# A change to a kernel

A Trainium2 kernel in raw Bass. Each change is traced through the code before it is run; then its result is given, and at the end why.

## The inputs

From the reference program:

~~~python
kernel_name = 'mk_decoder_postln_d1_seqx_r8_305cf8'
~~~

The reference program's inputs, by name, type and shape:

~~~text
x: float32 [2, 512, 128]
ctx_1024: float32 [2, 154, 128]
L0_attn_Wq: float32 [128, 128]
L0_attn_Wk: float32 [128, 128]
L0_attn_Wv: float32 [128, 128]
L0_attn_Wo: float32 [128, 128]
L0_attn_bo: float32 [128]
L0_xattn_Wq: float32 [128, 128]
L0_xattn_bq: float32 [128]
L0_xattn_Wk: float32 [128, 128]
L0_xattn_bk: float32 [128]
L0_xattn_Wv: float32 [128, 128]
L0_xattn_bv: float32 [128]
L0_xattn_Wo: float32 [128, 128]
L0_xattn_bo: float32 [128]
L0_ffn_gate_w: float32 [15, 128]
L0_ffn_fc1_w: float32 [15, 256, 128]
L0_ffn_fc1_b: float32 [15, 256]
L0_ffn_geglu_mult: float32 [15, 128]
L0_ffn_fc2_w: float32 [15, 128, 128]
L0_ffn_fc2_b: float32 [15, 128]
L0_ffn_s_fc1_w: float32 [512, 128]
L0_ffn_s_fc1_b: float32 [512]
L0_ffn_s_geglu_mult: float32 [256]
L0_ffn_s_fc2_w: float32 [128, 256]
L0_ffn_s_fc2_b: float32 [128]
~~~

## The kernel

This version passes the check below. Parts that the changes do not touch are left out, as marked.

~~~python
from contextlib import ExitStack
import concourse.bass as bass
from concourse import mybir
F32 = mybir.dt.float32
F32R = mybir.dt.float32r
BF16 = mybir.dt.bfloat16
ALU = mybir.AluOpType
ACT = mybir.ActivationFunctionType
AX = mybir.AxisListType
P = 128
D = 128
B, N = 2, 512
NT = B * N // P
TPB = N // P
H, DH = 16, 8
NS = 154
C2 = NS - P
QA = N - NS
QB0 = QA - 2 * P
QB = P - QB0
G = 4
E = 15
U = 17
LNEPS = 1e-5
EPS = 1e-6
NEG = -1e10
PAD = -3e38
SCALE = DH ** -0.5
UPL = 4
R = 4
WSPLIT = P
HK = [0,3,6,1,2,3,6,2,3,6]
XA, XB, XC, XD, XE, XF, XG, XH, XI = 5, 8, 1, 14, 0, 5, 8, 9, 1
LAG = 3
assert QB == C2 and QB0 + QB == P and U == 1 + UPL * 4
def build(nc, x, xT, ctxT, wA, boA, wqs, wks, bqs, bks, wv, bv, wo, wop, boX, gateT, w1T, b1, mult,
          w2T, b2, comb_dram, out):
    with ExitStack() as ctx:
        def sb(name, shape, dt=F32):
            return ctx.enter_context(nc.sbuf_tensor(name, shape, dt))
        def sem(name):
            return ctx.enter_context(nc.semaphore(name))
        bank = [ctx.enter_context(nc.psum_tensor(f"bank{i}", [P, 512], F32)) for i in range(8)]
        ident = sb("ident", [P, P])
        ident16 = sb("ident16", [P, P], BF16)
        identr = sb("identr", [P, P], F32R)
        headmask = sb("headmask", [P, P])
        selD = sb("selD", [P, P])
        maskf = sb("maskf", [P, 2, P])
        maskS = sb("maskS", [P, P], BF16)
        maskT = sb("maskT", [P, P], BF16)
        lomask = sb("lomask", [P, 2])
        mcol = sb("mcol", [P, 1])
        x_sb = sb("x_sb", [P, NT, D])
        xT_sb = sb("xT_sb", [P, NT * P])
        wA_sb = sb("wA_sb", [P, 4 * D])
        ctx_sb = sb("ctx_sb", [P, B * NS])
        bo_bc = sb("bo_bc", [P, 3, D])
        wqs_sb = sb("wqs_sb", [P, G, P])
        wks_sb = sb("wks_sb", [P, G, P])
        bqk_sb = sb("bqk_sb", [P, 2, G])
        wv_sb = sb("wv_sb", [P, D])
        wo_sb = sb("wo_sb", [P, D])
        wop_sb = sb("wop_sb", [P, G, D])
        gate_sb = sb("gate_sb", [P, 16])
        w1_sb = sb("w1_sb", [P, U, 2 * P])
        b1_sb = sb("b1_sb", [P, U, 2])
        mult_sb = sb("mult_sb", [P, U])
        w2_sb = sb("w2_sb", [P, U, D])
        b2_sb = sb("b2_sb", [16, D])
        ek = sb("ek", [P, 4, 2, P])
        ksb = sb("ksb", [P, NT, P])
        vsb = sb("vsb", [P, NT, P + 1])
        eq = sb("eq", [P, B, N])
        qT = sb("qT", [P, B, N])
        bd = sb("bd", [P, B, P + H])
        rden = sb("rden", [P, 4, 2, H])
        osb = sb("osb", [P, 4, 2, P])
        oT = sb("oT", [P, 2, 4, P])
        xb = sb("xb", [P, NT, D])
        y = sb("y", [P, NT, D])
        st = sb("st", [P, NT, 6])
        mv = sb("mv", [P, NT, 2])
        lnv = sb("lnv", [P, NT])
        rstd = sb("rstd", [P, NT])
        x1 = sb("x1", [P, NT, D])
        x1b = osb[:].rearrange("p i t d -> p (i t) d")
        epsc = sb("epsc", [P, 1])
        vx = sb("vx", [P, B, 2, D])
        va = sb("va", [P, B, 2, H, 32])
        mvT = sb("mvT", [P, B])
        mv_bc = sb("mv_bc", [P, B, P])
        mv_t2 = sb("mv_t2", [P, B, P])
        cb = sb("cb", [P, B, D])
        fullk = sb("fullk", [P, G, B * NS])
        fullq = fullk
        stacks = sb("stacks", [P, 2, G, B * NS], F32R)
        hisk = sb("hisk", [P, G, B * NS], F32R)
        hisq = hisk
        ks = stacks[:, 0, :, :]
        qs = stacks[:, 1, :, :]
        x1T = sb("x1T", [P, B, NS])
        mA = sb("mA", [P, B, H])
        mB = sb("mB", [P, B, H])
        mmA = sb("mmA", [P, G, P])
        mmB = sb("mmB", [P, G, P])
        pT1 = sb("pT1", [P, B, H, NS])
        pT2 = sb("pT2", [P, B, H, C2])
        oraw = sb("oraw", [P, B, G, NS])
        rdx = fullk[:].rearrange("p g (b n) -> p (g b n)", b=B).rearrange("p (b g n) -> p b g n", b=B, g=G)
        on = sb("on", [P, B, G, 2 * P])
        st2 = sb("st2", [P, NT, 6])
        mv2 = sb("mv2", [P, NT, 2])
        lnv2 = sb("lnv2", [P, NT])
        rstd2 = sb("rstd2", [P, NT])
        y2 = x_sb
        x2 = xb
        x2hi = sb("x2hi", [P, B, N], F32R)
        x2lo = sb("x2lo", [P, B, N], F32R)
        ghi = sb("ghi", [P, 16], F32R)
        glo = sb("glo", [P, 16], F32R)
        LG = E + 5
        lg = sb("lg", [P, NT, LG])
# ... lines 124 to 164 left out
        S = {n: sem(n) for n in names}
        slot_filled = [[sem(f"slot_filled{s}{j}") for j in range(UPL)] for s in range(B)]
        block = ctx.enter_context(nc.Block())
        PAIRS = [(2, 3), (6, 7), (0, 1), (4, 5)]
        POS = {t: 2 * i + j for i, pr in enumerate(PAIRS) for j, t in enumerate(pr)}
        NUMBANK = [4, 5, 0, 1]
        KSTBANK = [7, 2, 3, 6]
        WOBANK = [6, 7]
        ORDER2 = [0, 1, 4, 5, 2, 3, 6, 7]
        HALF = [ORDER2[0:4], ORDER2[4:8]]
        X2BANK = [7, 7]
        WOXBANK = [1, 5]
        OUTBANK = [4, 5]
        WALK = [(0, 7, False), (7, 15, True), (15, 22, False), (22, 30, True), (30, 2 * U, False)]
        def walk(engine, item, after={}):
            for n0, n1, loop in WALK:
                if not loop:
                    for n in range(n0, n1):
                        item(n, n // U, n % U, n)
                        for step in after.get(n, ()):
                            step()
                else:
                    with engine.Fori(0, (n1 - n0) // UPL) as i:
                        for j in range(UPL):
                            item(UPL * i + (n0 + j), n0 // U, UPL * i + (n0 + j - U * (n0 // U)), n0 + j)
        def hooks(*steps):
            after = {}
            for n, step in steps:
                after.setdefault(n, []).append(step)
            return after
        def PE_AFTER(wo_x, attended_x2, router, comb_transposes, y_transposes):
            return hooks((HK[0], lambda: wo_x(1)), (HK[1], attended_x2), (HK[2], lambda: router(1)),
                         (15, lambda: comb_transposes(1)), (20, lambda: y_transposes(0)))
        def back(n, s, u, k):
            if isinstance(n, int):
                return n - k, (n - k) // U, (n - k) % U
            return n - k, s, u - k
        def slot(k):
            return k // G, k % G
# ... lines 204 to 243 left out
        def _(pe):
# ... lines 245 to 263 left out
            def kstack(g):
                mm(bank[KSTBANK[g]][:, 0:B * NS], wks_sb[:, g, :], ctx_sb[:], start=True, stop=True).then_inc(S["kst_mm"], 1)
# ... lines 266 to 277 left out
            def num(i):
                b = PAIRS[i][0] // TPB
                pe.wait_ge(S["q_ready"], b + 1)
                pe.wait_ge(S["bdk_ready"], b + 1)
                if i == 2:
                    pe.wait_ge(S["bdk_ready"], B)
                if i < 2:
                    pe.wait_ge(S["q_ready"], i + 1)
                for j, t in enumerate(PAIRS[i]):
                    r = mm(bank[NUMBANK[i]][:, j * 256:j * 256 + P + H], qT[:, b, (t % TPB) * P:(t % TPB + 1) * P],
                           bd[:, b, :], start=True, stop=True)
                r.then_inc(S["num_mm"], 1)
            def o_transposes(i):
                pe.wait_ge(S["o_ready"], i + 1)
                if i == 0:
                    pe.wait_ge(S["c_ident"], 1)
                    pe.wait_ge(S["kst_full"], 2)
                if i == 2:
                    pe.wait_ge(S["kst_full"], 3)
                for j in range(2):
                    c = (i % 2) * 2 + j
                    r = nc.tensor.transpose(bank[2 + i // 2][:, c * P:(c + 1) * P], osb[:, i, j, :], ident[:])
                if i % 2:
                    r.then_inc(S["oT_mm"], 1)
            def wo_a(h):
                pe.wait_ge(S["oT_ready"], h + 1)
                if h == 0:
                    pe.wait_ge(S["kst_full"], 4)
                else:
                    pe.wait_ge(S["cb_ready"], 1)
                for c in range(4):
                    r = mm(bank[WOBANK[h]][:, c * P:(c + 1) * P], oT[:, h, c, :], wA_sb[:, 3 * D:4 * D], start=True, stop=True)
                r.then_inc(S["wo_mm"], 1)
# ... lines 311 to 316 left out
            for b in range(B):
                mm(bank[7][:, b:b + 1], vx[:, b, 0, :], mcol[:], start=True, stop=False)
                i = mm(bank[7][:, b:b + 1], vx[0:C2, b, 1, :], mcol[0:C2, :], start=False, stop=True)
            i.then_inc(S["mean_mm"], 1)
            o_transposes(1)
# ... lines 322 to 348 left out
            def scores(n):
# ... lines 350 to 354 left out
                for j in range(2):
                    v, g = slot(2 * c + j)
                    rows = slice(32 * v, 32 * v + 32)
                    mm(bk[:, j * NS:(j + 1) * NS], qs[rows, g, q0 + QB:q0 + NS], ks[rows, g, q0:q0 + NS],
                       start=(j == 0), stop=False, skip_group_check=True, tile_position=(32 * v, 0))
                for j in range(2):
                    v, g = slot(2 * c + j)
                    rows = slice(32 * v, 32 * v + 32)
                    b0 = 2 * NS + j * C2
                    mm(bk[0:QB, b0:b0 + C2], qs[rows, g, q0:q0 + QB], ks[rows, g, q0:q0 + C2],
                       start=False, stop=False, skip_group_check=True, tile_position=(32 * v, 0))
                mm(bk[0:QB, 2 * NS:2 * NS + 2 * C2].rearrange("p (h n) -> p h n", h=2), ident16[0:QB, 0:QB],
                   maskS[0:QB, 0:C2].unsqueeze(1).broadcast_to([QB, 2, C2]), start=False, stop=False, skip_group_check=True)
                mm(bk[:, 0:2 * NS].rearrange("p (h n) -> p h n", h=2)[:, :, C2:NS], ident16[:],
                   maskS[:].unsqueeze(1).broadcast_to([P, 2, P]), start=False, stop=True, skip_group_check=True)\
                    .then_inc(S["s_mm"], 1)
            def max_transposes(b):
                pe.wait_ge(S["mlo_ready"], 2 * (b + 1))
                if b:
                    pe.wait_ge(S["lg_ready"], 1)
                    pe.wait_ge(S["x2lo_ready"], 1)
                for g in range(G):
                    o = bank[6 + g // 2][:, (g % 2) * NS:(g % 2 + 1) * NS]
                    nc.tensor.transpose(o[:, 0:QB], mmB[0:QB, g, :], ident[0:QB, 0:QB])
                    r = nc.tensor.transpose(o[:, QB:NS], mmA[:, g, :], ident[:])
                r.then_inc(S["mt_mm"], 1)
            def scores_T(n):
# ... lines 382 to 387 left out
                for j in range(2):
                    v, g = slot(2 * c + j)
                    rows = slice(32 * v, 32 * v + 32)
                    mm(bk[:, j * NS:(j + 1) * NS], ks[rows, g, q0:q0 + P], qs[rows, g, q0:q0 + NS],
                       start=(j == 0), stop=False, skip_group_check=True, tile_position=(32 * v, 0))
                for j in range(2):
                    v, g = slot(2 * c + j)
                    rows = slice(32 * v, 32 * v + 32)
                    b0 = 2 * NS + j * C2
                    mm(bk[0:C2, b0:b0 + C2], ks[rows, g, q0 + P:q0 + NS], qs[rows, g, q0 + P:q0 + NS],
                       start=False, stop=False, skip_group_check=True, tile_position=(32 * v, 0))
                mm(bk[0:C2, 2 * NS:2 * NS + 2 * C2].rearrange("p (h n) -> p h n", h=2), ident16[0:C2, 0:C2],
                   maskT[0:C2, 0:C2].unsqueeze(1).broadcast_to([C2, 2, C2]), start=False, stop=False, skip_group_check=True)
                mm(bk[:, 0:2 * NS].rearrange("p (h n) -> p h n", h=2)[:, :, 0:P], ident16[:],
                   maskT[:].unsqueeze(1).broadcast_to([P, 2, P]), start=False, stop=True, skip_group_check=True)\
                    .then_inc(S["sT_mm"], 1)
            def pv(b, u):
                pe.wait_ge(S["p_ready"], 2 * (8 * b + 2 * u + 2))
                pe.wait_ge(S["va_ready"], 1 + 2 * B)
                if b == 1 and u == 0:
                    pe.wait_ge(S["oraw_ready"], 2)
                o = bank[4 + u // 2][:, (u % 2) * NS:(u % 2 + 1) * NS]
                for w in range(G):
                    k = G * u + w
                    mm(o[32 * w:32 * w + 32, :], va[:, b, 0, k, :], pT1[:, b, k, :], start=(u % 2 == 0), stop=False,
                       skip_group_check=True, tile_position=(0, 32 * w))
                for w in range(G):
                    k = G * u + w
                    r = mm(o[32 * w:32 * w + 32, P:NS], va[0:C2, b, 1, k, :], pT2[0:C2, b, k, :], start=False, stop=True,
                           skip_group_check=True, tile_position=(0, 32 * w))
                r.then_inc(S["pv_mm"], 1)
            def den_bc(b):
                pe.wait_ge(S["c_selD"], 1)
                for hf in range(2):
                    pe.wait_ge(S["oraw_ready"], 2 * b + hf + 1)
                    pe.wait_ge(S["cT_ready"], 1)
                    if b:
                        pe.wait_ge(S["rln_ready"], 2)
                    mm(bank[6 + hf][:, 0:2 * NS], selD[:], oraw[:, b, 2 * hf:2 * hf + 2, :].rearrange("p u n -> p (u n)"),
                       start=True, stop=True).then_inc(S["db_mm"], 1)
            def wo_x(b):
                pe.wait_ge(S["on_ready"], 2 * (b + 1))
                pe.wait_ge(S["ld_wop"], 16)
                pe.wait_ge(S["m_ready"], 32)
                if b:
                    pe.wait_ge(S["oraw_ready"], 4)
                for j in range(2):
                    o = bank[WOXBANK[b]][:, j * P:(j + 1) * P]
                    if j == 0:
                        mm(o, mv_t2[:, b, :], wo_sb[:], start=True, stop=False)
                    for u in range(G):
                        r = mm(o, on[:, b, u, j * P:(j + 1) * P], wop_sb[:, u, :], start=(u == 0 and j == 1),
                               stop=(u == G - 1))
                r.then_inc(S["wox_mm"], 1)
            def x2_transposes(s, part):
                if s:
                    pe.wait_ge(S["rln_ready"], 4)
                for c in (2 * part, 2 * part + 1):
                    pe.wait_ge(S["x2_ready"], 4 * s + c + 1)
                    r = nc.tensor.transpose(bank[X2BANK[s]][:, c * P:(c + 1) * P], x2[:, HALF[s][c], :], ident[:])
                if part:
                    r.then_inc(S["x2T_mm"], 1)
            def router(s):
                pe.wait_ge(S["x2hi_ready"], s + 1)
                pe.wait_ge(S["x2lo_ready"], s + 1)
                pe.wait_ge(S["g_lo"], 1)
                if s:
                    pe.wait_ge(S["rln_ready"], 4)
                for c in range(TPB):
                    o = bank[6][:, c * 16:(c + 1) * 16]
                    q = slice(c * P, (c + 1) * P)
                    mm(o, x2hi[:, s, q], ghi[:], start=True, stop=False)
                    mm(o, x2hi[:, s, q], glo[:], start=False, stop=False)
                    r = mm(o, x2lo[:, s, q], ghi[:], start=False, stop=True)
                r.then_inc(S["lg_mm"], 1)
            def comb_transposes(s):
                pe.wait_ge(S["comb_ready"], s + 1)
                if s == 0:
                    pe.wait_ge(S["qm_ready"], 4)
                for c in range(TPB):
                    r = nc.tensor.transpose(bank[7][0:16, c * P:(c + 1) * P], comb[:, s * TPB + c, :], ident[:])
                r.then_inc(S["cT_mm"], 1)
            for n in range(9):
                scores(n)
            max_transposes(0)
            scores(9)
            for c in range(8):
                scores_T(c)
                if c < 6:
                    scores(10 + c)
                if c >= 3 and c % 2:
                    pv(0, (c - 3) // 2)
                if c == XA:
                    pe.wait_ge(S["qm_ready"], 2)
                    x2_transposes(0, 0)
                    x2_transposes(0, 1)
                if c == XB:
                    router(0)
            if XB == 8:
                router(0)
            max_transposes(1)
            for c in range(8):
                scores_T(8 + c)
                if c == XC:
                    comb_transposes(0)
                if c == 1:
                    pv(0, 3)
                if c == 3:
                    den_bc(0)
                if c == 6:
                    wo_x(0)
                if c >= 3 and c % 2:
                    pv(1, (c - 3) // 2)
            pv(1, 3)
            den_bc(1)
            def fc1(n, s, r):
                pe.wait_ge(S["w1hi_ready"], n + 1)
                pe.wait_ge(S["w1lo_ready"], n + 1)
                pe.wait_ge(S["w1glo_ready"], n + 1)
                for part, (c, signal) in enumerate(((slice(P, 2 * P), "g_mm"), (slice(0, P), "h_mm"))):
                    bk = bank[2 * part + r % 2]
                    if r >= 2:
                        pe.wait_ge(S["gelu_done" if part == 0 else "a_ready"], n - 1)
                    mm(bk[:], w1hi[:, r % R, c], x2hi[:, s, :], start=True, stop=False)
                    mm(bk[:], w1hi[:, r % R, c], x2lo[:, s, :], start=False, stop=False)
                    mm(bk[:], w1lo[:, r % R, c], x2hi[:, s, :], start=False, stop=True).then_inc(S[signal], 1)
            def fc2(n, s, r, last=False):
                pe.wait_ge(S["w2lo_ready"], n + 1)
                pe.wait_ge(S["alo_ready"], n + 1)
                o = bank[OUTBANK[s]][:]
                mm(o, w2hi[:, r % R, :], ahi[:, r % R, :], start=False, stop=False, skip_group_check=True)
                mm(o, w2hi[:, r % R, :], alo[:, r % R, :], start=False, stop=False, skip_group_check=True)
                i = mm(o, w2lo[:, r % R, :], ahi[:, r % R, :], start=False, stop=last, skip_group_check=True)
                i.then_inc(S["fc2_mm"], 1)
            def residual(s):
                mm(bank[OUTBANK[s]][:], identr[:], x2hi[:, s, :], start=True, stop=False, skip_group_check=True)
                mm(bank[OUTBANK[s]][:], identr[:], x2lo[:, s, :], start=False, stop=False, skip_group_check=True)
            def gated_bias(s):
                pe.wait_ge(S["cT_ready"], s + 1)
                pe.wait_ge(S["ld_small"], 48)
                mm(bank[OUTBANK[s]][:], b2_sb[:], combT[:, s, :], start=False, stop=False, skip_group_check=True)
            def y_transposes(s):
                pe.wait_ge(S[f"yT{s}_ready"], 1)
                for k in range(TPB):
                    r = nc.tensor.transpose(bank[6 + s][:, k * P:(k + 1) * P], yT[:, s, k * P:(k + 1) * P], ident[:])
                r.then_inc(S["yt_mm"], 1)
            def ffn_item(n, s, u, r):
                if isinstance(n, int) and n % U == 0 and n:
                    pe.wait_ge(S["y2_ready"], 2)
                    residual(1)
                    gated_bias(1)
                fc1(n, s, r)
                if r >= LAG:
                    m, ms, _ = back(n, s, u, LAG)
                    fc2(m, ms, r - LAG, last=isinstance(m, int) and m == U - 1)
            def attended_x2():
                x2_transposes(1, 0)
                x2_transposes(1, 1)
            pe.wait_ge(S["c_ident16"], 2)
            residual(0)
            gated_bias(0)
            pe.wait_ge(S["p_ready"], 32)
            pe.wait_ge(S["y2_ready"], 1)
            walk(pe, ffn_item, PE_AFTER(wo_x, attended_x2, router, comb_transposes, y_transposes))
            for m in range(2 * U - LAG, 2 * U):
                fc2(m, 1, m, last=(m == 2 * U - 1))
            y_transposes(1)
        @block.gpsimd
        def _(pool):
            pool.memset(vsb[:, :, P:P + 1], 1.0).then_inc(S["c_misc"], 1)
            pool.memset(mcol[:], 1.0 / NS).then_inc(S["c_misc"], 1)
            pool.memset(epsc[:], LNEPS).then_inc(S["c_misc"], 1)
            pool.memset(headmask[:], 1.0).then_inc(S["c_headmask"], 1)
            pool.memset(ident[:], 0.0).then_inc(S["c_zero"], 1)
            pool.wait_ge(S["c_headmask"], 1)
            hm = headmask[:].rearrange("p (h d) -> p h d", d=DH)
            pool.affine_select(out=hm, in_=hm, compare_op=ALU.is_ge, fill=0.0, base=0,
                               pattern=[[-DH, H], [0, DH]], channel_multiplier=1).then_inc(S["c_headmask"], 1)
            pool.wait_ge(S["c_headmask"], 2)
            pool.affine_select(out=hm, in_=hm, compare_op=ALU.is_ge, fill=0.0, base=DH - 1,
                               pattern=[[DH, H], [0, DH]], channel_multiplier=-1).then_inc(S["c_headmask"], 1)
            pool.wait_ge(S["c_zero"], 1)
            pool.affine_select(out=ident[:], in_=ident[:], compare_op=ALU.not_equal, fill=1.0, base=0,
                               pattern=[[-1, P]], channel_multiplier=1).then_inc(S["c_ident"], 1)
            pool.memset(mv_t2[:], 0.0).then_inc(S["c_mvt0"], 1)
            pool.wait_ge(S["ld_x"], 16)
            pool.wait_ge(S["ld_bias"], 80)
            for t0, t1 in PAIRS:
                pool.tensor_tensor(xb[:, t0:t1 + 1, :], x_sb[:, t0:t1 + 1, :],
                                   bo_bc[:, 0:1, :].broadcast_to([P, 2, D]), ALU.add).then_inc(S["xb_ready"], 1)
            pool.memset(maskf[:], 0.0).then_inc(S["c_maskf"], 1)
            pool.memset(selD[:], 0.0).then_inc(S["c_selD0"], 1)
            pool.wait_ge(S["c_maskf"], 1)
            pool.affine_select(out=maskf[:, 0, :], in_=maskf[:, 0, :], compare_op=ALU.is_ge, fill=NEG, base=0,
                               pattern=[[-1, P]], channel_multiplier=1).then_inc(S["c_maskf"], 1)
            pool.affine_select(out=maskf[:, 1, :], in_=maskf[:, 1, :], compare_op=ALU.is_ge, fill=NEG, base=0,
                               pattern=[[1, P]], channel_multiplier=-1).then_inc(S["c_maskf"], 1)
            pool.wait_ge(S["c_selD0"], 1)
            sd = selD[:].rearrange("p (w c) -> p w c", c=32)
            pool.affine_select(out=sd, in_=sd, compare_op=ALU.not_equal, fill=1.0, base=-DH,
# ... lines 588 to 616 left out
            def w1lo_stage(n, u, r):
                pool.wait_ge(S["w1hi_ready"], n + 1)
                pool.tensor_tensor(w1lo[:, r % R, 0:WSPLIT], w1_sb[:, bass.ds(u, 1), 0:WSPLIT].rearrange("p a n -> p (a n)"),
                                   w1hi[:, r % R, 0:WSPLIT].bitcast(F32), ALU.subtract).then_inc(S["w1lo_ready"], 1)
# ... lines 621 to 643 left out
        def _(dve):
# ... lines 645 to 672 left out
            def kfull(g):
                dve.wait_ge(S["kst_mm"], g + 1)
                dve.tensor_scalar(fullk[:, g, :], bank[KSTBANK[g]][:, 0:B * NS], bqk_sb[:, 1, g:g + 1], None, add_)                    .then_inc(S["kst_full"], 1)
            def normalise(i):
                dve.wait_ge(S["num_mm"], i + 1)
                o = bank[NUMBANK[i]][:].rearrange("p (t n) -> p t n", t=2)
                dve.tensor_scalar(rden[:, i, :, :], o[:, :, P:P + H], EPS, None, add_).then_inc(S["den_ready"], 1)
                dve.wait_ge(S["den_ready"], i + 1)
                dve.reciprocal(rden[:, i, :, :], rden[:, i, :, :]).then_inc(S["rden_ready"], 1)
                dve.wait_ge(S["rden_ready"], i + 1)
                dve.tensor_tensor(osb[:, i, :, :].rearrange("p t (h d) -> p t h d", h=H),
                                  o[:, :, 0:P].rearrange("p t (h d) -> p t h d", h=H),
                                  rden[:, i, :, :].unsqueeze(3).broadcast_to([P, 2, H, DH]), mul_).then_inc(S["o_ready"], 1)
# ... lines 686 to 701 left out
            def stats(src, st_, mv_, tiles, n0, s_st, s_mv):
                for t in tiles:
                    dve.bn_stats(st_[:, t, :], src(t)).then_inc(S[s_st], 1)
                for n, t in enumerate(tiles):
                    dve.wait_ge(S[s_st], n0 + n + 1)
                    dve.bn_aggr(mv_[:, t, :], st_[:, t, :]).then_inc(S[s_mv], 1)
            def apply(dst, src, mv_, rs, tiles, signal):
                for t in tiles:
                    dve.tensor_scalar(dst[:, t, :], src(t), mv_[:, t, 0:1], rs[:, t:t + 1], sub_, mul_).then_inc(S[signal], 1)
            def first_norm(h):
                dve.wait_ge(S["wo_mm"], h + 1)
                for q in range(2):
                    i = 2 * h + q
                    t = PAIRS[i][0]
                    dve.wait_ge(S["xb_ready"], i + 1)
                    dve.tensor_tensor(y[:, t:t + 2, :], bank[WOBANK[h]][:, q * 256:(q + 1) * 256].rearrange("p (t d) -> p t d", t=2),
                                      xb[:, t:t + 2, :], add_).then_inc(S["y_ready"], 1)
                dve.wait_ge(S["y_ready"], 2 * h + 2)
                stats(lambda t: y[:, t, :], st, mv, PAIRS[2 * h] + PAIRS[2 * h + 1], 4 * h, "st_done", "mv_ready")
            def first_apply(h):
                dve.wait_ge(S["rstd_ready"], h + 1)
                apply(x1, lambda t: y[:, t, :], mv, rstd, PAIRS[2 * h] + PAIRS[2 * h + 1], "x1_ready")
# ... lines 724 to 740 left out
            def maxima(n):
                b, c = divmod(n, 8)
                bk = bank[n % 2]
                dve.wait_ge(S["s_mm"], n + 1)
                dve.tensor_reduce(mA[:, b, 2 * c:2 * c + 2], bk[:, 0:2 * NS].rearrange("p (h n) -> p h n", h=2), AX.X, ALU.max)                    .then_inc(S["m_ready"], 1)
                dve.tensor_reduce(mB[0:QB, b, 2 * c:2 * c + 2], bk[0:QB, 2 * NS:2 * NS + 2 * C2].rearrange("p (h n) -> p h n", h=2),
                                  AX.X, ALU.max).then_inc(S["m_ready"], 1)
# ... lines 748 to 767 left out
            def second_norm(tiles, n0):
                stats(lambda t: y2[:, t, :], st2, mv2, tiles, n0, "st2_done", "mv2_ready")
            def second_apply(tiles, n):
                dve.wait_ge(S["rstd2_ready"], n)
                apply(x2, lambda t: y2[:, t, :], mv2, rstd2, tiles, "x2_ready")
            def w1glo_stage(n, u, r):
                dve.wait_ge(S["w1hi_ready"], n + 1)
                dve.tensor_tensor(w1lo[:, r % R, WSPLIT:], w1_sb[:, bass.ds(u, 1), WSPLIT:].rearrange("p a n -> p (a n)"),
                                  w1hi[:, r % R, WSPLIT:].bitcast(F32), sub_).then_inc(S["w1glo_ready"], 1)
            def b1g_stage(n, u, r):
                dve.tensor_copy(b1g[:, r % R:r % R + 1], b1_sb[:, bass.ds(u, 1), 1:2].rearrange("p a b -> p (a b)"))\
                    .then_inc(S["b1g_ready"], 1)
            def w2lo_stage(n, u, r):
                dve.wait_ge(S["w2hi_ready"], n + 1)
                dve.scalar_tensor_tensor(out=w2lo[:, r % R, :], in0=w2_sb[:, bass.ds(u, 1), :].rearrange("p a n -> p (a n)"),
                                         scalar=mult_sb[:, bass.ds(u, 1)], in1=w2hi[:, r % R, :].bitcast(F32), op0=mul_, op1=sub_)\
                    .then_inc(S["w2lo_ready"], 1)
            def o_normalise(b):
                dve.wait_ge(S["c_on0"], 1)
                for hf in range(2):
                    dve.wait_ge(S["rdx_ready"], 2 * b + hf + 1)
                    dve.tensor_tensor(on[:, b, 2 * hf:2 * hf + 2, QB0:2 * P], oraw[:, b, 2 * hf:2 * hf + 2, :],
                                      rdx[:, b, 2 * hf:2 * hf + 2, :], mul_).then_inc(S["on_ready"], 1)
            def attended(b, apply_=True):
                dve.wait_ge(S["wox_mm"], b + 1)
                dve.wait_ge(S["x1b_ready"], 2 * b + 2)
                t = b * TPB + 2
                dve.tensor_tensor(y2[:, t:t + 2, :], bank[WOXBANK[b]][:, 0:2 * P].rearrange("p (t d) -> p t d", t=2), x1b[:, t:t + 2, :], add_)                    .then_inc(S["y2_ready"], 1)
                dve.wait_ge(S["y2_ready"], b + 1)
                second_norm((t, t + 1), 4 + 2 * b)
                if apply_:
                    second_apply((t, t + 1), 2 + b)
            def x2_split(b):
                dve.wait_ge(S["x2hi_ready"], b + 1)
                dve.tensor_tensor(x2lo[:, b, :], bank[X2BANK[b]][:], x2hi[:, b, :].bitcast(F32), sub_).then_inc(S["x2lo_ready"], 1)
            def gates_logits(b):
                T = slice(b * TPB, (b + 1) * TPB)
                dve.wait_ge(S["lg_mm"], b + 1)
                dve.wait_ge(S["c_lg0"], 2)
                dve.tensor_copy(lg[:, T, 0:E], bank[6][:, 0:TPB * 16].rearrange("p (t e) -> p t e", e=16)[:, :, 0:E])                    .then_inc(S["lg_ready"], 1)
            def gates(b):
                T = slice(b * TPB, (b + 1) * TPB)
                dve.wait_ge(S["lg_ready"], b + 1)
                for t in range(b * TPB, (b + 1) * TPB):
                    dve.max(top[:, t, :], lg[:, t, 0:E]).then_inc(S["top_ready"], 1)
                dve.wait_ge(S["top_ready"], TPB * (b + 1))
                dve.tensor_copy(vals[:, T, 0:3], top[:, T, 0:3]).then_inc(S["vals_ready"], 1)
                dve.tensor_tensor(dl[:, T, :], lg[:, T, 0:E], top[:, T, 0:1].broadcast_to([P, TPB, E]), sub_).then_inc(S["dl_ready"], 1)
                dve.wait_ge(S["vals_ready"], b + 1)
                for t in range(b * TPB, (b + 1) * TPB):
                    dve.match_replace(rep[:, t, :], vals[:, t, :], lg[:, t, :], PAD).then_inc(S["rep_ready"], 1)
                dve.wait_ge(S["rep_ready"], TPB * (b + 1))
                dve.tensor_tensor(sel[:, T, :], rep[:, T, 0:E], lg[:, T, 0:E], ALU.not_equal).then_inc(S["sel_ready"], 1)
                dve.wait_ge(S["el_ready"], b + 1)
                dve.wait_ge(S["sel_ready"], b + 1)
                dve.tensor_tensor(em[:, T, :], el[:, T, :], sel[:, T, :], mul_).then_inc(S["em_ready"], 1)
                dve.tensor_reduce(zs[:, T], el[:, T, :], AX.X, add_).then_inc(S["zs_ready"], 1)
                dve.wait_ge(S["em_ready"], b + 1)
                dve.tensor_reduce(s3[:, T], em[:, T, :], AX.X, add_).then_inc(S["s3_ready"], 1)
                dve.wait_ge(S["s3_ready"], b + 1)
                dve.wait_ge(S["zs_ready"], b + 1)
                dve.scalar_tensor_tensor(out=dn[:, T], in0=zs[:, T], scalar=1e-20, in1=s3[:, T], op0=mul_, op1=add_)                    .then_inc(S["dn_ready"], 1)
                dve.wait_ge(S["dn_ready"], b + 1)
                dve.reciprocal(rd[:, T], dn[:, T]).then_inc(S["rd_ready"], 1)
                dve.wait_ge(S["rd_ready"], b + 1)
                dve.wait_ge(S["c_comb0"], 1)
                dve.tensor_tensor(comb[:, T, 0:E], em[:, T, :], rd[:, T].unsqueeze(2).broadcast_to([P, TPB, E]), mul_)                    .then_inc(S["comb_ready"], 1)
            for n in range(8):
                maxima(n)
                if n == 4:
                    dve.wait_ge(S["ld_gate"], 16)
                    dve.wait_ge(S["c_gate0"], 1)
                    dve.tensor_copy(ghi[:], gate_sb[:]).then_inc(S["g_hi"], 1)
                    dve.wait_ge(S["g_hi"], 1)
                    dve.tensor_tensor(glo[:], gate_sb[:], ghi[:].bitcast(F32), sub_).then_inc(S["g_lo"], 1)
                    dve.tensor_copy(identr[:], ident[:]).then_inc(S["c_ident16"], 1)
            maxima_split(0, 0)
            maxima(8)
            maxima_split(0, 1)
            for n in range(9, 16):
                maxima(n)
                if n == 9:
                    dve.wait_ge(S["y2a_ready"], 4)
                    second_norm((0, 1, 4, 5), 0)
                if n == 10:
                    second_apply((0, 1, 4, 5), 1)
                if n == XD:
                    x2_split(0)
            maxima_split(1, 0)
            if XE == 0:
                gates_logits(0)
            maxima_split(1, 1)
            if XE == 1:
                gates_logits(0)
            gates(0)
            dve.wait_ge(S["ld_small"], 48)
            dve.wait_ge(S["ld_w1"], 16)
            dve.wait_ge(S["ld_w2"], 16)
            b1g_stage(0, 0, 0)
            b1g_stage(1, 1, 1)
            for n in range(R):
                w1glo_stage(n, n, n)
                w2lo_stage(n, n, n)
            o_normalise(0)
            attended(0)
            o_normalise(1)
            def act_product(n, u, r):
                dve.wait_ge(S["gc_ready"], n + 1)
                dve.wait_ge(S["h_mm"], n + 1)
                if r >= 2:
                    dve.wait_ge(S["alo_ready"], n - 1)
                dve.scalar_tensor_tensor(out=a[:, r % 2, :], in0=bank[2 + r % 2][:],
                                         scalar=b1_sb[:, bass.ds(u, 1), 0:1].rearrange("p a b -> p (a b)"),
                                         in1=gl[:, r % 2, :], op0=add_, op1=mul_).then_inc(S["a_ready"], 1)
            def act_lo(n, r):
                dve.wait_ge(S["ahi_ready"], n + 1)
                dve.tensor_tensor(alo[:, r % R, :], a[:, r % 2, :], ahi[:, r % R, :].bitcast(F32), sub_)\
                    .then_inc(S["alo_ready"], 1)
            def dve_item(n, s, u, r):
                static = isinstance(n, int)
                if r >= 1:
                    m, _, mu = back(n, s, u, 1)
                    act_product(m, mu, r - 1)
                if r >= 2:
                    m, _, mu = back(n, s, u, 2)
                    act_lo(m, r - 2)
                if r >= 2:
                    m, _, mu = back(n, s, u, 2)
                    if r - 2 >= R:
                        w2lo_stage(m, mu, r - 2)
                    if not static or n + 2 < 2 * U:
                        m, _, mu = back(n, s, u, -2)
                        w1glo_stage(m, mu, r + 2)
                        dve.wait_ge(S["gelu_done"], n - 1)
                if not static or n + 2 < 2 * U:
                    m, _, mu = back(n, s, u, -2)
                    b1g_stage(m, mu, r + 2)
            def third_norm(b):
                dve.wait_ge(S["yt_mm"], b + 1)
                T = range(b * TPB, (b + 1) * TPB)
                src = lambda t: bank[6 + t // TPB][:, (t % TPB) * P:(t % TPB + 1) * P]
                stats(src, st3, mv3, T, 4 * b, "st3_done", "mv3_ready")
            def third_apply(b):
                T = range(b * TPB, (b + 1) * TPB)
                src = lambda t: bank[6 + t // TPB][:, (t % TPB) * P:(t % TPB + 1) * P]
                dve.wait_ge(S["rstd3_ready"], b + 1)
                apply(res, src, mv3, rstd3, T, "res_ready")
            walk(dve, dve_item, hooks((HK[3], lambda: attended(1, apply_=False)), (HK[4], lambda: second_apply((6, 7), 3)),
                                      (HK[5], lambda: x2_split(1)), (HK[6], lambda: (gates_logits(1), gates(1))), (21, lambda: third_norm(0))))
            n = 2 * U - 1
            act_lo(n - 1, n - 1)
            w2lo_stage(n - 1, U - 2, n - 1)
            w2lo_stage(n, U - 1, n)
            act_product(n, U - 1, n)
            act_lo(n, n)
            third_apply(0)
            third_norm(1)
            third_apply(1)
        @block.scalar
        def _(act):
            def A(out, in_, f, **kw):
                return nc.scalar.activation(out, in_, f, **kw)
            act.preload_act_table_set("natural_log_exp_and_others")
            for b in range(B):
                act.dma_start(xT_sb[:, b * N:(b + 1) * N], xT[:, b * N:(b + 1) * N]).then_inc(S[f"ld_xT{b}"], 16)
            for i in range(4):
                o = bank[i][:].rearrange("p (t n) -> p t n", t=2)
                act.wait_ge(S["kv_mm"], i + 1)
                A(ek[:, i, :, :], o[:, :, 0:P], ACT.Exp).then_inc(S["ek_done"], 1)
                A(vsb[:, 2 * i:2 * i + 2, 0:P], o[:, :, P:2 * P], ACT.Copy).then_inc(S["v_ready"], 1)
            for b in range(B):
                act.wait_ge(S["q_mm"], b + 1)
                A(eq[:, b, :], bank[4 + b][:], ACT.Exp).then_inc(S["eq_done"], 1)
            def rsqrt(mv_view, ln_view, rs_view, n, names):
                act.wait_ge(S["c_misc"], 3)
                A(ln_view, mv_view, ACT.Ln, bias=epsc[:, 0:1]).then_inc(S[names[0]], 1)
                act.wait_ge(S[names[0]], n)
                A(rs_view, ln_view, ACT.Exp, scale=-0.5).then_inc(S[names[1]], 1)
            def tiles_of(tensor, k0):
                return tensor[:].rearrange("p (b k) -> p b k", b=B)[:, :, k0:k0 + 2]
            def var_of(tensor, k0):
                return tensor[:].rearrange("p (b k) s -> p b k s", b=B)[:, :, k0:k0 + 2, 1]
            for h in range(2):
                act.wait_ge(S["oT_mm"], h + 1)
                A(oT[:, h, :, :].rearrange("p c n -> p (c n)"), bank[2 + h][:], ACT.Copy).then_inc(S["oT_ready"], 1)
            act.wait_ge(S["mv_ready"], 4)
            rsqrt(var_of(mv, 2), tiles_of(lnv, 2), tiles_of(rstd, 2), 1, ("lnv_done", "rstd_ready"))
            for b in range(B):
                act.wait_ge(S["x1T_mm"], b + 1)
                A(x1T[:, b, :], bank[4 + b][:, QB0:2 * P], ACT.Copy).then_inc(S["x1T_ready"], 1)
            act.wait_ge(S["mv_ready"], 8)
            rsqrt(var_of(mv, 0), tiles_of(lnv, 0), tiles_of(rstd, 0), 2, ("lnv_done", "rstd_ready"))
            act.wait_ge(S["lomask_ready"], 2)
            for g in range(G):
                act.wait_ge(S["qst_full"], g + 1)
                A(hisq[:, g, :], fullq[:, g, :], ACT.Copy, scale=lomask[:, 0:1]).then_inc(S["qst_his"], 1)
            def probabilities(n):
                b, c = divmod(n, 8)
                bk = bank[2 + n % 2]
                act.wait_ge(S["sT_mm"], n + 1)
                A(pT1[:, b, 2 * c:2 * c + 2, :], bk[:, 0:2 * NS].rearrange("p (h n) -> p h n", h=2), ACT.Exp).then_inc(S["p_ready"], 1)
                A(pT2[0:C2, b, 2 * c:2 * c + 2, :], bk[0:C2, 2 * NS:2 * NS + 2 * C2].rearrange("p (h n) -> p h n", h=2), ACT.Exp)                    .then_inc(S["p_ready"], 1)
            def o_copy(b, hf):
                act.wait_ge(S["pv_mm"], 4 * b + 2 * hf + 2)
                A(oraw[:, b, 2 * hf:2 * hf + 2, :], bank[4 + hf][:, 0:2 * NS].rearrange("p (u n) -> p u n", u=2), ACT.Copy)                    .then_inc(S["oraw_ready"], 1)
            def attended_rsqrt(b):
                t = slice(b * TPB + 2, b * TPB + 4)
                act.wait_ge(S["mv2_ready"], 6 + 2 * b)
                rsqrt(mv2[:, t, 1], lnv2[:, t], rstd2[:, t], 2 + b, ("lnv2_done", "rstd2_ready"))
            def x2_hi(b):
                act.wait_ge(S["x2T_mm"], b + 1)
                A(x2hi[:, b, :], bank[X2BANK[b]][:], ACT.Copy).then_inc(S["x2hi_ready"], 1)
            def gate_exp(b):
                T = slice(b * TPB, (b + 1) * TPB)
                act.wait_ge(S["dl_ready"], b + 1)
                A(el[:, T, :], dl[:, T, :], ACT.Exp).then_inc(S["el_ready"], 1)
            def comb_copy(s):
                act.wait_ge(S["cT_mm"], s + 1)
                A(combT[:, s, :], bank[7][0:16, :], ACT.Copy).then_inc(S["cT_ready"], 1)
            def den_inverse(b):
                for hf in range(2):
                    act.wait_ge(S["db_mm"], 2 * b + hf + 1)
                    if b == 0:
                        act.wait_ge(S["qs_ready"], G)
                    A(rdx[:, b, 2 * hf:2 * hf + 2, :], bank[6 + hf][:, 0:2 * NS].rearrange("p (u n) -> p u n", u=2), ACT.Ln)\
                        .then_inc(S["rln_ready"], 1)
                for hf in range(2):
                    act.wait_ge(S["rln_ready"], 2 * b + hf + 1)
                    A(rdx[:, b, 2 * hf:2 * hf + 2, :], rdx[:, b, 2 * hf:2 * hf + 2, :], ACT.Exp, scale=-1.0)\
                        .then_inc(S["rdx_ready"], 1)
            def w1hi_stage(u, r):
                A(w1hi[:, r % R, :], w1_sb[:, bass.ds(u, 1), :].rearrange("p a n -> p (a n)"), ACT.Copy).then_inc(S["w1hi_ready"], 1)
            def w2hi_stage(u, r):
                A(w2hi[:, r % R, :], w2_sb[:, bass.ds(u, 1), :].rearrange("p a n -> p (a n)"), ACT.Copy,
                  scale=mult_sb[:, bass.ds(u, 1)]).then_inc(S["w2hi_ready"], 1)
            for n in range(16):
                probabilities(n)
                if n == XI:
                    act.wait_ge(S["mv2_ready"], 4)
                    rsqrt(var_of(mv2, 0), tiles_of(lnv2, 0), tiles_of(rstd2, 0), 1, ("lnv2_done", "rstd2_ready"))
                if n == XF:
                    x2_hi(0)
                if n == XG:
                    gate_exp(0)
                if n == XH:
                    comb_copy(0)
                if n == 7:
                    o_copy(0, 0)
                if n == 7:
                    act.wait_ge(S["ld_w1"], 16)
                    act.wait_ge(S["ld_w2"], 16)
                    act.wait_ge(S["ld_small"], 48)
                    for r in range(R):
                        w1hi_stage(r, r)
                        w2hi_stage(r, r)
                if n == 9:
                    o_copy(0, 1)
                if n == 11:
                    den_inverse(0)
                if n == 14:
                    attended_rsqrt(0)
            o_copy(1, 0)
            o_copy(1, 1)
            den_inverse(1)
            def gelu(n, r):
                act.wait_ge(S["g_mm"], n + 1)
                act.wait_ge(S["b1g_ready"], n + 1)
                A(gl[:, r % 2, :], bank[r % 2][:], ACT.Gelu, bias=b1g[:, r % R:r % R + 1]).then_inc(S["gelu_done"], 1)
            def act_hi(n, r):
                act.wait_ge(S["a_ready"], n + 1)
                if r >= R:
                    act.wait_ge(S["fc2_mm"], n - R + 1)
                A(ahi[:, r % R, :], a[:, r % 2, :], ACT.Copy).then_inc(S["ahi_ready"], 1)
            def act_item(n, s, u, r):
                if r >= 2:
                    m, _, mu = back(n, s, u, 2)
                    act_hi(m, r - 2)
                    if r - 2 >= R:
                        w2hi_stage(mu, r - 2)
                gelu(n, r)
                if r >= 2 and (not isinstance(n, int) or n + 2 < 2 * U):
                    _, _, mu = back(n, s, u, -2)
                    w1hi_stage(mu, r + 2)
            def with_exp_table(step):
                act.preload_act_table_set("natural_log_exp_and_others")
                step()
                act.preload_act_table_set("gelu_and_others")
            def yT_copy():
                act.wait_ge(S["fc2_mm"], U)
                A(yT[:, 0, :], bank[OUTBANK[0]][:], ACT.Copy).then_inc(S["yT0_ready"], 1)
            def third_rsqrt(b):
                t = slice(b * TPB, (b + 1) * TPB)
                act.wait_ge(S["mv3_ready"], 4 * b + 4)
                rsqrt(mv3[:, t, 1], lnv3[:, t], rstd3[:, t], b + 1, ("lnv3_done", "rstd3_ready"))
            def comb_copy_store():
                comb_copy(1)
                act.wait_ge(S["cT_ready"], 2)
                act.dma_start(comb_dram[:, 1, :], combT[0:E, 1, :]).then_inc(S["comb_stored1"], 16)
            act.preload_act_table_set("gelu_and_others")
            walk(act, act_item, hooks((HK[7], lambda: with_exp_table(lambda: attended_rsqrt(1))), (HK[8], lambda: x2_hi(1)),
                                      (HK[9], lambda: with_exp_table(lambda: gate_exp(1))), (15, comb_copy_store),
                                      (20, yT_copy)))
            m = 2 * U - 1
            act_hi(m - 1, m - 1)
            w2hi_stage(U - 2, m - 1)
            w2hi_stage(U - 1, m)
            act.preload_act_table_set("natural_log_exp_and_others")
            act_hi(m, m)
            third_rsqrt(0)
            act.wait_ge(S["fc2_mm"], 2 * U)
            A(yT[:, 1, :], bank[OUTBANK[1]][:], ACT.Copy).then_inc(S["yT1_ready"], 1)
            third_rsqrt(1)
def kernel(**inputs):
    import numpy as np
    import concourse.bacc as bacc
    from concourse.bass_utils import run_bass_kernel_spmd as run
    I = {k: np.asarray(v) for k, v in inputs.items()}
    c = np.ascontiguousarray
    def stacked(w, last):
        w = w.reshape(w.shape[:-1] + (G, G, 1, DH))
        w = np.concatenate([w, w, w, np.broadcast_to(np.asarray(last, w.dtype), w.shape)], axis=-2)
        return w.reshape(w.shape[:-4] + (G, P))
    none, ones = np.zeros(DH), np.arange(DH) < 2
    wq, wk = I["L0_xattn_Wq"], I["L0_xattn_Wk"]
    wo = I["L0_xattn_Wo"]
    wop = np.zeros((G, 32, G, D), wo.dtype)
    wop[:, 0:DH, :, :] = wo.reshape(G, G, DH, D).transpose(0, 2, 1, 3)
    f1, s1 = I["L0_ffn_fc1_w"], I["L0_ffn_s_fc1_w"]
    s1 = s1.reshape(2, 2, P, D).transpose(1, 0, 2, 3).reshape(2, 2 * P, D)
    sb1 = I["L0_ffn_s_fc1_b"].reshape(2, 2, P).transpose(1, 0, 2)
    f2, s2 = I["L0_ffn_fc2_w"], I["L0_ffn_s_fc2_w"]
    s2 = s2.reshape(D, 2, P).transpose(1, 0, 2)
    arrays = {
        "x": c(I["x"]),
        "xT": c(I["x"].transpose(2, 0, 1).reshape(D, B * N)),
        "ctxT": c(I["ctx_1024"].transpose(2, 0, 1).reshape(D, B * NS)),
        "wA": c(np.concatenate([I["L0_attn_W" + n].T for n in "qkvo"], axis=1)),
        "boA": c(I["L0_attn_bo"]),
        "wqs": c(stacked(wq, none)),
        "wks": c(stacked(wk, none)),
        "bqs": c(stacked(I["L0_xattn_bq"], none).T),
        "bks": c(stacked(I["L0_xattn_bk"], ones).T),
        "wv": c(I["L0_xattn_Wv"]),
        "bv": c(I["L0_xattn_bv"]),
        "wo": c(wo),
        "wop": c(wop.reshape(P, G, D)),
        "boX": c(I["L0_xattn_bo"]),
        "gateT": c(I["L0_ffn_gate_w"].T),
        "w1T": c(np.concatenate([s1, f1]).transpose(2, 0, 1)),
        "b1": c(np.concatenate([sb1, I["L0_ffn_fc1_b"].reshape(E, 2, P)]).transpose(2, 0, 1)),
        "mult": c(np.concatenate([I["L0_ffn_s_geglu_mult"].reshape(2, P), I["L0_ffn_geglu_mult"]]).T),
        "w2T": c(np.concatenate([s2, f2]).transpose(2, 0, 1)),
        "b2": c(np.concatenate([I["L0_ffn_fc2_b"], I["L0_ffn_s_fc2_b"][None]])),
    }
    nc = bacc.Bacc("TRN2", target_bir_lowering=False, num_devices=1)
    args = {n: nc.dram_tensor(n + "_d", v.shape, mybir.dt.from_np(v.dtype), kind="ExternalInput").ap() for n, v in arrays.items()}
    comb_dram = nc.dram_tensor("comb_d", (E, B, N), F32, kind="Internal").ap()
    out = nc.dram_tensor("out_d", (B, N, D), F32, kind="ExternalOutput").ap()
# ... lines 1126 to 1129 left out
~~~

## The check

Each version is built for the chip and then run in the instruction-level simulator with its race detector on. The run must end, and the outputs must be finite and agree with the reference within bounds. A version can fail by a data race, a semaphore race, a deadlock, NaN or inf, wrong values, a read of memory that it has not written, or a refusal by the build. The simulator fills memory that was never written with NaN and refuses most reads of bytes that still belong to an earlier tile.

## Change 1, to the kernel above

~~~diff
--- before.py
+++ after.py
@@ -30,7 +30,7 @@
 R = 4
 WSPLIT = P
 HK = [0,3,6,1,2,3,6,2,3,6]
-XA, XB, XC, XD, XE, XF, XG, XH, XI = 5, 8, 1, 14, 0, 5, 8, 9, 1
+XA, XB, XC, XD, XE, XF, XG, XH, XI, XJ, XK = 5, 8, 3, 14, 0, 5, 8, 12, 1, 5, 14
 LAG = 3
 assert QB == C2 and QB0 + QB == P and U == 1 + UPL * 4
 def build(nc, x, xT, ctxT, wA, boA, wqs, wks, bqs, bks, wv, bv, wo, wop, boX, gateT, w1T, b1, mult,
@@ -494,7 +494,7 @@
                     pv(0, 3)
                 if c == 3:
                     den_bc(0)
-                if c == 6:
+                if c == XJ:
                     wo_x(0)
                 if c >= 3 and c % 2:
                     pv(1, (c - 3) // 2)
@@ -869,8 +869,12 @@
                 w1glo_stage(n, n, n)
                 w2lo_stage(n, n, n)
             o_normalise(0)
-            attended(0)
+            attended(0, apply_=False)
+            if XK < 17:
+                second_apply((2, 3), 2)
             o_normalise(1)
+            if XK == 17:
+                second_apply((2, 3), 2)
             def act_product(n, u, r):
                 dve.wait_ge(S["gc_ready"], n + 1)
                 dve.wait_ge(S["h_mm"], n + 1)
@@ -1024,11 +1028,15 @@
                     o_copy(0, 1)
                 if n == 11:
                     den_inverse(0)
-                if n == 14:
+                if n == XK:
                     attended_rsqrt(0)
             o_copy(1, 0)
             o_copy(1, 1)
+            if XK == 16:
+                attended_rsqrt(0)
             den_inverse(1)
+            if XK == 17:
+                attended_rsqrt(0)
             def gelu(n, r):
                 act.wait_ge(S["g_mm"], n + 1)
                 act.wait_ge(S["b1g_ready"], n + 1)
~~~

### Trace

1. The diff, hunk by hunk.
   - Constants line: XC goes from 1 to 3 and XH from 9 to 12. XJ = 5 and XK = 14 are new. XA, XB, XD, XE, XF, XG and XI keep their values.
   - PE, second `scores_T` loop: `wo_x(0)` moves from `c == 6` to `c == XJ`, that is 5. It touches bank 1 and `on_ready`, `ld_wop`, `m_ready`, `wox_mm`.
   - XC also moves `comb_transposes(0)` on PE from c = 1 to c = 3. It touches bank 7 and `comb_ready`, `qm_ready`, `cT_mm`.
   - XH moves `comb_copy(0)` on ACT from n = 9 to n = 12. It touches bank 7, `combT`, `cT_mm` and `cT_ready`.
   - DVE: `attended(0)` is split into `attended(0, apply_=False)` and `second_apply((2, 3), 2)`, with a dead branch for XK == 17.
   - ACT: `attended_rsqrt(0)` moves to `n == XK`, with dead branches for 16 and 17.

2. DVE split. `attended(b, apply_=True)` ends with `second_apply((t, t + 1), 2 + b)`. For b = 0, t = 0·TPB + 2 = 2, so the old call was `second_apply((2, 3), 2)`. With XK = 14, `XK < 17` holds, and the same call follows at once with the same arguments, before `o_normalise(1)`. The emitted sequence is identical. The XK == 17 branch emits nothing.

3. ACT `attended_rsqrt(0)`. XK = 14 selects the same place as the old literal 14, after `probabilities(14)`. Neither the XK == 16 nor the XK == 17 branch emits anything. This hunk leaves the program unchanged.

4. `wo_x(0)` at c = 5. In the loop body the order at c = 5 becomes `scores_T(13)`, `wo_x(0)`, `pv(1, 1)`. Its waits are `on_ready >= 2`, `ld_wop >= 16` and `m_ready >= 32`. `on_ready` 2 comes from `o_normalise(0)` on DVE, which waits `rdx_ready` 1 and 2 from `den_inverse(0)` at n = 11 on ACT. Does that wait need anything PE issues after c = 5? `den_inverse(0)` needs `probabilities(11)` and `db_mm` 2, and `db_mm` comes from `den_bc(0)` at c = 3, earlier on PE. So the move of `wo_x(0)` adds no cycle by itself, provided `den_bc(0)` completes. Bank 1 is also used by odd `scores` and `maxima`. `m_ready >= 32` counts two increments for each of the 16 `maxima`, so every read of bank 1 by them is done.

5. Now the pair XC and XH. On PE the second loop at c = 3 runs in this order: `scores_T(8 + c)` = `scores_T(11)`; `if c == XC: comb_transposes(0)`; `if c == 3: den_bc(0)`; then `pv(1, 0)`. Is the placement of `comb_transposes(0)` before `den_bc(0)` enough for what `den_bc(0)` waits on?

6. `den_bc(0)`, hf = 0, waits `pe.wait_ge(S["oraw_ready"], 1)` and `pe.wait_ge(S["cT_ready"], 1)`, then issues the matmul into bank 6 with `.then_inc(S["db_mm"], 1)`. `cT_ready` is incremented by `comb_copy(s)`: `A(combT[:, s, :], bank[7][0:16, :], ACT.Copy).then_inc(S["cT_ready"], 1)`. The wait keeps `den_bc`'s hf = 1 write of bank 7 behind the copy of `combT` out of that bank. So `db_mm` cannot leave 0 until ACT has run `comb_copy(0)`.

7. ACT walk of `for n in range(16)`.
   - n = 0: `probabilities(0)`.
   - n = 7: `o_copy(0, 0)`, giving `oraw_ready` 1, then the w1hi and w2hi stages.
   - n = 8: `x2_hi(0)` and `gate_exp(0)` are governed by XF = 5 and XG = 8, unchanged.
   - n = 9: formerly `comb_copy(0)` ran here, before `o_copy(0, 1)`. Now only `o_copy(0, 1)`, giving `oraw_ready` 2.
   - n = 11: `probabilities(11)` waits `sT_mm >= 12`, which `scores_T(11)` gives; then `if n == 11: den_inverse(0)`.
   - n = 12: `probabilities(12)`, then `if n == XH: comb_copy(0)`.

8. `den_inverse(0)`, hf = 0, starts with `act.wait_ge(S["db_mm"], 1)`. ACT therefore stands at n = 11 until `db_mm` is 1. The instruction that would raise `cT_ready` to 1 stands later in the same ACT stream, at n = 12. PE stands in `den_bc(0)` until `cT_ready` is 1, and the matmul that raises `db_mm` stands after that wait. ACT waits for PE and PE waits for ACT.

9. Can another increment break the cycle? The printed increments of `cT_ready` are those of `comb_copy(0)` and `comb_copy(1)`. The second sits in `comb_copy_store`, a hook at walk item 15, long after this loop, and it is followed by `act.wait_ge(S["cT_ready"], 2)`, so the total is two, one for each s. `db_mm` is incremented in `den_bc` alone, and `den_bc(1)` follows the loop on PE. The left-out lines of `scores_T` and the pool code do not appear among these uses; a third increment would let `gated_bias(1)` pass before its `combT` half was written, so none is to be expected. The Trainium skill page on the architecture says that engines have their own instruction streams and synchronize only through semaphores, so neither stream can step past its wait.

10. A second closure in the same place: even if `den_inverse(0)` were not there, `probabilities(12)` waits `sT_mm >= 13`, which is `scores_T(12)` at c = 4 on PE, after `den_bc(0)`. `comb_copy(0)` after it would again lie behind PE's wait on `cT_ready`. In the earlier version, `comb_transposes(0)` after `scores_T(9)` and `comb_copy(0)` after `probabilities(9)` both came ahead of this pair, so the wait was met.

11. Does some fault come earlier? Up to `scores_T(11)` the moved items only remove work from PE and ACT. `comb_transposes(0)` waits `comb_ready >= 1` and `qm_ready >= 4`. `gates(0)` raises the first on DVE after `maxima_split(1, 1)`, with `el_ready` from `gate_exp(0)` at n = 8. `pv(0, 3)` at c = 1 no longer has the transposes in front of it, and it writes bank 5, not bank 7. Nothing there is unordered by the move.

12. Weighing: the DVE and `attended_rsqrt` hunks change nothing, and `wo_x(0)` at c = 5 closes. The pair XC = 3, XH = 12 yields a cycle on every schedule: PE in `den_bc(0)` on `cT_ready`, ACT in `den_inverse(0)` on `db_mm`. The forecast is a deadlock, with DVE then waiting in `o_normalise(0)` on `rdx_ready`.

Verdict before the run: it deadlocks (chance of passing: 2 in 100).

### Result

The version deadlocked.

~~~text
DeadlockException: Deadlock detected!
simulate(): machine quiescent with 11 timeline(s) still parked — deadlock:
  Core 0: PE waits for ACT, ACT waits for PE.
  The program has branches, so an instruction said to be still to come may never run.
  Core 0: PE is stuck at I-602 (Matmult, kernel.py:426): cT_ready (Sem222) is 0 and must be >= 1. ACT I-2721 (Activation, kernel.py:933) would add 1, but comes 8 instructions after I-2708, where ACT is stuck; 1 more instruction would add to it.
  Core 0: ACT is stuck at I-2708 (EventSemaphore, just before kernel.py:933): db_mm (Sem192) is 0 and must be >= 1. PE I-602 (Matmult, kernel.py:426) would add 1, but PE is stuck at it; 3 more instructions would add to it.
  Core 0: PL is stuck at I-1325 (EventSemaphore, just before kernel.py:626): pv_mm (Sem190) is 4 and must be >= 8. PE I-616 (Matmult, kernel.py:416) would add 1, but comes 11 instructions after I-602, where PE is stuck; 3 more instructions would add to it.
  Core 0: DVE is stuck at I-1885 (TensorTensor, kernel.py:789): rdx_ready (Sem193) is 0 and must be >= 1. ACT I-2714 (Activation, kernel.py:933) would add 1, but comes 4 instructions after I-2708, where ACT is stuck; 3 more instructions would add to it.
  Core 0: SP is stuck at I-72 (DMACopy, kernel.py:225): cT_ready (Sem222) is 0 and must be >= 1. ACT I-2721 (Activation, kernel.py:933) would add 1, but comes 
~~~

## Why change 1 failed

Another version passed the same check. Against the failing version:

~~~diff
--- before.py
+++ after.py
@@ -30,7 +30,7 @@
 R = 4
 WSPLIT = P
 HK = [0,3,6,1,2,3,6,2,3,6]
-XA, XB, XC, XD, XE, XF, XG, XH, XI, XJ, XK = 5, 8, 3, 14, 0, 5, 8, 12, 1, 5, 14
+XA, XB, XC, XD, XE, XF, XG, XH, XI, XJ, XK = 5, 8, 3, 14, 0, 5, 8, 11, 1, 7, 15
 LAG = 3
 assert QB == C2 and QB0 + QB == P and U == 1 + UPL * 4
 def build(nc, x, xT, ctxT, wA, boA, wqs, wks, bqs, bks, wv, bv, wo, wop, boX, gateT, w1T, b1, mult,
~~~

The fault is a cycle between two engine streams. On PE, `den_bc(0)` at `c == 3` does `pe.wait_ge(S["cT_ready"], 1)` before the matmul that increments `db_mm`. On ACT, `den_inverse(0)` at `n == 11` waits for `db_mm` to reach 1. The first increment of `cT_ready` comes from `comb_copy(0)`, which XH = 12 places at `n == 12`, behind that wait in the same stream.

The message names both halves: PE I-602 has `cT_ready` at 0, ACT I-2708 has `db_mm` at 0, and I-2721, which would help PE, comes after I-2708. DVE, PL and SP are stuck downstream.

In the first passing kernel the same waits stood, but XH = 9 put the copy before `den_inverse(0)` and XC = 1 put its transposes at `c == 1`. The repair's XH = 11 also works, because within one trip `if n == XH` precedes `if n == 11`. The copy then needs only `comb_transposes(0)` at `c == 3`, which precedes `den_bc(0)`. This cures the cycle. XJ = 7 and XK = 15 are not needed for it; XH alone was not run.

A chip would hang too (not run there): the Trainium skill's page on debugging hangs lists an unsatisfiable set of semaphore waits as a cause, and its PSUM page calls the ScalarE queue strict FIFO.

The trace in hindsight. The forecast was right. Steps 6 to 8 decided it: `den_bc(0)` on `cT_ready`, `den_inverse(0)` on `db_mm`, and `comb_copy(0)` one trip later. Step 9 leaned on left-out lines with "none is to be expected". The message settles that: only ACT I-2721 and "1 more instruction" add to `cT_ready`, and `db_mm` has four adders, matching two calls of `den_bc` with two halves each. Step 12's guess that DVE would wait on `rdx_ready` is confirmed by I-1885. Step 10's second cycle, through `probabilities(12)` and `scores_T(12)` at `c = 4`, was not reached in this run. It shows why a copy left after `probabilities(12)` would still be too late; the passing version avoids it with XH = 11.

To carry over. When a copy is moved later in one engine's stream, list the waits it now stands behind, and check whether any needs an instruction on another engine that itself waits for that copy. Within one loop trip, the order of the `if` lines decides.
